# A change to a kernel

A Trainium2 kernel in raw Bass. Each change is traced through the code before it is run; then its result is given, and at the end why.

## The inputs

From the reference program:

~~~python
kernel_name = 'mk_gnn_resnorm_d4_gnn_r8_4a4dd9'
~~~

The reference program's inputs, by name, type and shape:

~~~text
x: float32 [6250, 128]
src: int32 [106250]
dst: int32 [106250]
edge_attr_64: float32 [106250, 64]
node_vec: float32 [6250]
L0_gnn_Wrel1: float32 [512, 128]
L0_gnn_brel1: float32 [512]
L0_gnn_Wroot1: float32 [512, 128]
L0_gnn_g1: float32 [512]
L0_gnn_b1: float32 [512]
L0_gnn_Wrel2: float32 [512, 512]
L0_gnn_brel2: float32 [512]
L0_gnn_Wroot2: float32 [512, 512]
L0_gnn_g2: float32 [512]
L0_gnn_b2: float32 [512]
L0_gnn_Wcls: float32 [128, 512]
L0_gnn_bcls: float32 [128]
L1_gnn_W1: float32 [128, 128]
L1_gnn_b1: float32 [128]
L1_gnn_W2: float32 [128, 128]
L3_gnn_Wl: float32 [128, 128]
L3_gnn_bl: float32 [128]
L3_gnn_Wr: float32 [128, 128]
L3_gnn_br: float32 [128]
L3_gnn_We: float32 [64, 128]
L3_gnn_att: float32 [4, 32]
L3_gnn_bias_out: float32 [128]
L3_gnn_gn_weight: float32 [128]
L3_gnn_gn_bias: float32 [128]
L3_gnn_gn_mean_scale: float32 [128]
~~~

## The kernel

This version passes the check below. Parts that the changes do not touch are left out, as marked.

~~~python
import concourse.bass as bass
from concourse import mybir
from contextlib import ExitStack
F32 = mybir.dt.float32
BF16 = mybir.dt.bfloat16
I32 = mybir.dt.int32
ALU = mybir.AluOpType
ACT = mybir.ActivationFunctionType
AX = mybir.AxisListType
N = 6250
E = 106250
F = 128
DH = 512
DE = 64
HEADS = 4
C = F // HEADS
FN = F + 1
FH = F + HEADS
P = 128
# ... lines 20 to 25 left out
U = 16
GS = 4
NG = U // GS
# ... lines 29 to 39 left out
FX = F + 2 * HEADS + DE
# ... lines 41 to 46 left out
W = 2 * F + 1
# ... lines 48 to 55 left out
class Memory:
    def __init__(self, nc, ctx):
        self.nc, self.ctx, self.sems = nc, ctx, []
# ... lines 59 to 63 left out
    def sb(self, name, shape, dt=F32):
        return self.ctx.enter_context(self.nc.sbuf_tensor(name, shape, dt))
    def bank(self, name):
        return self.ctx.enter_context(self.nc.psum_tensor(name, [P, 512], F32))
# ... lines 68 to 74 left out
def prepare(nc, g, a):
    with ExitStack() as ctx:
# ... lines 77 to 102 left out
        start_ps = m.bank("start_ps")
        tr_ps = [m.bank(f"tr_ps{i}") for i in range(2)]
# ... lines 105 to 123 left out
        with nc.Block() as block:
# ... lines 125 to 185 left out
            def _(s):
# ... lines 187 to 198 left out
                s.dma_start(g.T[:, :], g.trow[0:SPX].unsqueeze(0)).then_inc(s_Tl, 16)
# ... lines 200 to 216 left out
            def _(v):
# ... lines 218 to 234 left out
                for T in range(1, NT):
                    link(v.tensor_scalar(less[:, :], dst_f[:, :], float(T * P), 0.0, ALU.is_lt, ALU.add,
                                         accum_out=cnt[:, T - 1:T]))
# ... lines 238 to 243 left out
                for b in range(KB):
                    col = slice(b, b + 1)
# ... lines 246 to 279 left out
def max_pass(nc, g, tag, table, acc, clear=False):
    with ExitStack() as ctx:
        m = Memory(nc, ctx)
        ring = m.sb(f"ring{tag}", [P, U, W])
# ... lines 284 to 293 left out
        hotT = m.sb(f"hotT{tag}", [P, 2, GS * P], BF16)
# ... lines 295 to 300 left out
        msgT = [m.bank(f"msgT{tag}{i}") for i in range(2)]
        runT = [m.bank(f"runT{tag}{i}") for i in range(2)]
        sel = [m.bank(f"sel{tag}{i}") for i in range(2)]
        where = [m.bank(f"where{tag}{i}") for i in range(2)]
# ... lines 305 to 328 left out
        with nc.Block() as block:
            @block.gpsimd
            def _(p):
                if clear:
                    p.memset(zero[:, :], 0.0).then_inc(s_zero, 1)
                def body(it):
                    for k in range(U):
# ... lines 336 to 342 left out
                        p.indirect_dma_start(out=ring[:, k, :], out_offset=None, in_=table,
# ... lines 344 to 362 left out
            def _(s):
# ... lines 364 to 371 left out
                def places(turn, G, q):
# ... lines 373 to 381 left out
                    s.activation(hotT[:, q % 2, :], apart[:, :], ACT.Relu, scale=-1.0, bias=1.0).then_inc(s_hotT, 1)
# ... lines 383 to 386 left out
                def body(it):
                    for q in range(NG):
# ... lines 389 to 393 left out
                        for k in range(GS):
                            ins = s.activation(sgn[:, q % 2, k, :], ring[:, q * GS + k, F:2 * F], ACT.Copy,
# ... lines 396 to 405 left out
            def _(t):
# ... lines 407 to 428 left out
                def positions(G, q):
                    t.load(regs, g.T[0:1, bass.ds(G * GS, GS)])
                    T = [t.snap(r, min_val=0, max_val=NT - 1) for r in regs]
                    wait(t, s_hotT, G + 1)
                    wait(t, s_c, (G - 2) * NCH + 1)
                    for k in range(GS):
                        ins = t.matmul(where[q % 2][:, 3 * k:3 * k + 3], hotT[:, q % 2, k * P:(k + 1) * P],
                                       g.pos3.rearrange("p t i -> p (t i)")[:, bass.ds(T[k] * 3, 3)], start=True, stop=True)
# ... lines 437 to 453 left out
            def _(v):
# ... lines 455 to 463 left out
                def load_tiles(G):
                    v.load(aregs, g.T[0:1, bass.ds(G * GS, GS)])
# ... lines 466 to 474 left out
                def add(G, q, k, T):
# ... lines 476 to 478 left out
                    to = acc[:, bass.ds(T[k] * P, P)]
                    v.tensor_tensor(to, to, sel[q % 2][:, k * P:(k + 1) * P], ALU.add).then_inc(s_acc, 1)
                def message(G, q, k):
# ... lines 482 to 485 left out
                    ins = v.scalar_tensor_tensor(
                        out=msg[:, q % 2, k, :], in0=ring[:, q * GS + k, 0:F], scalar=w2[:, q % 2, k:k + 1],
# ... lines 488 to 490 left out
                def step(it, q, last=0):
# ... lines 492 to 494 left out
                    at = lambda lag: (G - lag, (q - lag) % NG)
                    new, adds, msgs = on(0), on(4), on(1)
                    if adds:
                        A = [v.snap(r, min_val=0, max_val=NT - 1) for r in aregs]
                        for k in range(GS):
                            add(*at(4), k, A)
# ... lines 501 to 504 left out
                    if on(2):
                        scan(*at(2), it if q >= 2 else it - 1, ((q - 2) % NG) // 2)
                    if on(3):
                        load_tiles(G - 3)
                    if new:
# ... lines 510 to 515 left out
                        poss = ring[:, q * GS:(q + 1) * GS, 2 * F]
# ... lines 517 to 523 left out
                    if msgs:
                        message(*at(1), 0)
                        message(*at(1), 1)
# ... lines 527 to 529 left out
                    if msgs:
                        message(*at(1), 2)
                        message(*at(1), 3)
# ... lines 533 to 551 left out
        self.eng, self.sem, self.base, self.per, self.n = eng, sem, it * per, per, 0
# ... lines 553 to 576 left out
HT = -(-ET // NTP)
def layer0(nc, g, a, tag, first, second):
    with ExitStack() as ctx:
        m = Memory(nc, ctx)
        KD = DH // P
        sb = lambda name, shape: m.sb(name + tag, shape)
# ... lines 583 to 600 left out
        tr = [m.bank(f"tr{tag}{j}") for j in range(2)]
        big = [m.bank(f"big{tag}{j}") for j in range(2)]
        small = [m.bank(f"small{tag}{j}") for j in range(2)]
        s_w = m.sem("s_w" + tag)
# ... lines 605 to 628 left out
        with nc.Block() as block:
            @block.sync
            def _(s):
                for to, of in loads:
                    s.dma_start(to, of).then_inc(s_w, 16)
                def body(it):
                    for j in range(2):
                        T = it * 2 + j
                        if first:
                            act.wait(s, it, "h1T", j)
                            s.dma_start(g.hT[bass.ds(T * P, P), :], hT[0][:, j, :]).then_inc(s_store[j], 16)
                            act.wait(s, it, "hr", j)
                            for q in range(KD):
                                s.dma_start(g.hq[q][bass.ds(T * P, P), 0:F], hr[:, j, q * F:(q + 1) * F]
                                            ).then_inc(s_store[j], 16)
                        if second:
                            if not isinstance(it, int):
                                pe.wait(s, it - 1, "h2", j)
                            s.dma_start(hT[0][:, j, :], g.hT[bass.ds(T * P, P), :]).then_inc(s_load[j], 16)
                            s.dma_start(agg2[:, j, :].rearrange("p (q n) -> p q n", q=KD),
                                        g.agg2[:, :, bass.ds(T * P, P)].rearrange("q p n -> p q n")
# ... lines 650 to 698 left out
            def _(t):
                t.wait_ge(s_w, 16 * len(loads))
# ... lines 701 to 753 left out
            def _(v):
                v.wait_ge(s_w, 16 * len(loads))
# ... lines 756 to 811 left out
def first_layer(nc, g, a):
# ... lines 813 to 815 left out
    with ExitStack() as ctx:
# ... lines 817 to 834 left out
        tr = [m.bank(f"trb{j}") for j in range(2)]
        big = [m.bank(f"bigb{j}") for j in range(2)]
        small = [m.bank(f"smallb{j}") for j in range(2)]
        s_w, s_chain, s_go = m.sem("s_wb"), m.sem("s_chainb"), m.sem("s_gob")
# ... lines 839 to 855 left out
        with nc.Block() as block:
# ... lines 857 to 868 left out
            def _(s):
                for to, of in loads:
                    s.dma_start(to, of).then_inc(s_w, 16)
# ... lines 872 to 881 left out
            def _(s):
                s.wait_ge(s_w, 16 * len(loads))
# ... lines 884 to 921 left out
            def _(t):
                t.wait_ge(s_w, 16 * len(loads))
# ... lines 924 to 973 left out
            def _(v):
                v.wait_ge(s_w, 16 * len(loads))
                def body(it):
                    ch = Chain(v, s_chain, it, LINKS)
                    counted = [0]
                    def count(n):
                        for c in range(counted[0], counted[0] + n):
# ... lines 981 to 990 left out
                            if k == HT - 1:
# ... lines 992 to 994 left out
                                at = bass.ds((it * 2 + i) * HT, HT)
# ... lines 996 to 998 left out
                                v.tensor_tensor(move[:, :], move[:, :], g.other[:, at], ALU.bitwise_and).then_inc(s_cv, 1)
                                v.wait_ge(s_cv, (it * 2 + i) * 4 + 3)
                                v.tensor_tensor(place[:, i, :], g.place[:, at], move[:, :], ALU.bitwise_xor).then_inc(s_cv, 1)
# ... lines 1002 to 1074 left out
def all_have_equal(nc, g):
    CH = 512
    chunks = [(lo, min(CH, N - lo)) for lo in range(0, N, CH)]
    with ExitStack() as ctx:
# ... lines 1079 to 1083 left out
        shown = [m.bank(f"shown{i}") for i in range(2)]
# ... lines 1085 to 1107 left out
def sum_pass(nc, g, tag, table, acc):
    with ExitStack() as ctx:
        m = Memory(nc, ctx)
        ring = m.sb(f"ring{tag}", [P, U, FN])
        idx = m.sb(f"idx{tag}", [P, U], I32)
        hot = m.sb(f"hot{tag}", [P, NG, GS, P])
        sel = [[m.bank(f"sel{tag}{i}{j}") for j in range(2)] for i in range(2)]
# ... lines 1115 to 1119 left out
        with nc.Block() as block:
            @block.gpsimd
            def _(p):
                p.memset(ring[:, :, :], 1.0).then_inc(s_one, 1)
                p.wait_ge(s_one, 1)
                def body(it):
                    for k in range(U):
# ... lines 1127 to 1133 left out
                        p.indirect_dma_start(out=ring[:, k, 0:F], out_offset=None, in_=table,
# ... lines 1135 to 1138 left out
            def _(t):
                t.wait_ge(s_one, 1)
                def body(it):
                    for q in range(NG):
# ... lines 1143 to 1146 left out
                        for k in range(GS):
                            ins = t.matmul(sel[q % 2][k // 2][:, (k % 2) * FN:(k % 2 + 1) * FN], hot[:, q, k, :],
                                           ring[:, q * GS + k, :], start=True, stop=True)
# ... lines 1150 to 1152 left out
            def _(v):
# ... lines 1154 to 1160 left out
                def add(G, q):
                    v.load(regs, g.T[0:1, bass.ds(G * GS, GS)])
                    T = [v.snap(r, min_val=0, max_val=NT - 1) for r in regs]
                    wait(v, s_sel, G + 1)
                    for k in range(GS):
                        wait(v, s_acc, G * GS + k)
                        to = acc[:, bass.ds(T[k] * FN, FN)]
# ... lines 1168 to 1201 left out
def scatter_pass(nc, g):
    HP = U * P // 2
    with ExitStack() as ctx:
# ... lines 1205 to 1208 left out
        hotT = m.sb("hotT2", [P, 2, GS * P])
        same = m.sb("same2", [P, 2, GS, P])
# ... lines 1211 to 1213 left out
        before = m.sb("before2", [P, GS])
# ... lines 1215 to 1219 left out
        vps = [m.bank(f"vps2{i}") for i in range(2)]
        sps = [m.bank(f"sps2{i}") for i in range(2)]
# ... lines 1222 to 1235 left out
        with nc.Block() as block:
# ... lines 1237 to 1263 left out
            def _(s):
# ... lines 1265 to 1267 left out
                def body(it):
                    for h in range(2):
                        if not isinstance(it, int):
                            s.wait_ge(s_same, it * NG - NG + 2 * h + 2)
                        at = bass.ds(it * (U * P) + h * HP, HP)
                        s.dma_start(dstb[:, h, :], g.drelflat[at].partition_broadcast(P)).then_inc(s_b[h], 16)
                        s.dma_start(srcb[:, h, :], g.srcflat[at].partition_broadcast(P)).then_inc(s_b[h], 16)
# ... lines 1275 to 1292 left out
            def _(t):
# ... lines 1294 to 1302 left out
                def body(it):
                    for q in range(NG):
                        G = it * NG + q
                        t.load(regs, g.T[0:1, bass.ds(G * GS, GS)])
                        T = [t.snap(r, min_val=0, max_val=NT - 1) for r in regs]
                        wait(t, s_hot, G + 1)
                        wait(t, s_vc, G - 1)
                        for k in range(GS):
                            ins = t.matmul(vps[q % 2][:, k * F:(k + 1) * F], hotT[:, q % 2, k * P:(k + 1) * P],
                                           g.xflat[:, bass.ds(T[k] * F, F)], start=True, stop=True)
# ... lines 1313 to 1318 left out
            def _(v):
# ... lines 1320 to 1322 left out
                def body(it):
                    for q in range(NG):
# ... lines 1325 to 1330 left out
                        v.tensor_scalar(hotT[:, q % 2, :], dstb[:, h, off:off + GS * P], g.iota_p[:, :], None,
# ... lines 1332 to 1373 left out
def dense_tables(nc, g, a):
    with ExitStack() as ctx:
# ... lines 1376 to 1389 left out
        first, after = m.sb("first_t", [P, KB]), m.sb("after_t", [P, KB])
# ... lines 1391 to 1393 left out
        tr = [m.bank(f"trt{i}") for i in range(2)]
        badp = m.bank("badp")
# ... lines 1396 to 1494 left out
def dense_sum(nc, g):
# ... lines 1496 to 1500 left out
    with ExitStack() as ctx:
# ... lines 1502 to 1510 left out
        ps = [m.bank(f"pss{i}") for i in range(BANKS)]
# ... lines 1512 to 1516 left out
        with nc.Block() as block:
# ... lines 1518 to 1525 left out
            def _(t):
                t.wait_ge(s_x, SPLIT)
                def tile(S, b, k):
                    wait(t, s_add, S - BANKS + 1)
                    for T in range(NT):
                        ins = t.matmul(ps[b * WC + k][:, 0:3 * F + 1], mat[:, b, T, k * P:(k + 1) * P],
                                       x3[:, T, 0:3 * F + 1], start=T == 0, stop=T == NT - 1)
# ... lines 1533 to 1552 left out
            def _(v):
# ... lines 1554 to 1560 left out
                for c in range(NT // part):
                    at = slice(c * part, (c + 1) * part)
                    r = rest[:, c % 2, :, :]
                    hi, mid, lo = (x3[:, at, i * F:(i + 1) * F] for i in range(3))
                    link(v.tensor_copy(hi, x2[:, at, :]))
                    v.wait_ge(s_x, n)
                    link(v.tensor_tensor(r, x2[:, at, :], hi, ALU.subtract))
# ... lines 1568 to 1611 left out
def dense_pass(nc, g):
# ... lines 1613 to 1616 left out
    with ExitStack() as ctx:
# ... lines 1618 to 1622 left out
        ps = [m.bank(f"psd{i}") for i in range(4)]
        s_x, s_ld, s_pe, s_add = m.sem("s_xd"), [m.sem(f"s_ldd{i}") for i in range(2)], m.sem("s_ped"), m.sem("s_addd")
        tmp = m.sb("tmpd", [P, 4, F])
        with nc.Block() as block:
# ... lines 1627 to 1645 left out
            def _(t):
                t.wait_ge(s_x, 4 * NT // part)
                def tile(S, b, k):
                    wait(t, s_add, S - 3)
                    for T in range(NT):
                        ins = t.matmul(ps[k][:, 0:3 * F], mat[:, b, T, k * P:(k + 1) * P],
                                       x3[:, T, :, :].rearrange("p i f -> p (i f)"), start=T == 0, stop=T == NT - 1)
# ... lines 1653 to 1662 left out
            def _(v):
# ... lines 1664 to 1668 left out
                for c in range(NT // part):
                    at = slice(c * part, (c + 1) * part)
                    r = rest[:, c % 2, :, :]
                    link(v.tensor_copy(x3[:, at, 0, :], g.x[:, at, :]))
                    v.wait_ge(s_x, n)
                    link(v.tensor_tensor(r, g.x[:, at, :], x3[:, at, 0, :], ALU.subtract))
                    v.wait_ge(s_x, n)
                    link(v.tensor_copy(x3[:, at, 1, :], r))
                    v.wait_ge(s_x, n)
                    link(v.tensor_tensor(x3[:, at, 2, :], r, x3[:, at, 1, :], ALU.subtract))
# ... lines 1679 to 1705 left out
def layer3_nodes(nc, g, a):
    with ExitStack() as ctx:
# ... lines 1708 to 1713 left out
        tr = [m.bank(f"tr3{j}") for j in range(2)]
        lr = [m.bank(f"lr3{j}") for j in range(2)]
        s_w = m.sem("s_w3")
# ... lines 1717 to 1720 left out
        with nc.Block() as block:
            @block.sync
            def _(s):
                for c, (w, b) in enumerate((("L3_gnn_Wl", "L3_gnn_bl"), ("L3_gnn_Wr", "L3_gnn_br"))):
                    s.dma_start(wlr[:, c, :], a[w][:, :]).then_inc(s_w, 16)
                    s.dma_start(bias[:, c, :], a[b].partition_broadcast(P)).then_inc(s_w, 16)
# ... lines 1727 to 1736 left out
            @block.scalar
            def _(s):
                def body(it):
                    for j in range(2):
                        if not isinstance(it, int):
                            pe.wait(s, it - 1, "xT", j)
                        s.activation(xs[:, j, :], g.xflat[:, bass.ds((it * 2 + j) * F, F)], ACT.Copy).then_inc(act.sem, 1)
                    for j in range(2):
                        pe.wait(s, it, "xT", j)
                        s.activation(xT[:, j, :], tr[j][:, 0:P], ACT.Copy).then_inc(act.sem, 1)
                turns(s, body, HALF_TILES)
            @block.tensor
            def _(t):
                t.wait_ge(s_w, 64)
                def body(it):
                    for j in range(2):
                        act.wait(t, it, "xs", j)
                        t.transpose(tr[j][:, 0:P], xs[:, j, :], g.ident[:, :]).then_inc(pe.sem, 1)
                    for j in range(2):
                        act.wait(t, it, "xT", j)
                        if not isinstance(it, int):
                            dve.wait(t, it - 1, "xr", j)
                        t.matmul(lr[j][:, 0:2 * F], xT[:, j, :], wlr[:, :, :].rearrange("p c f -> p (c f)"),
                                 start=True, stop=True).then_inc(pe.sem, 1)
                turns(t, body, HALF_TILES)
            @block.vector
            def _(v):
                v.wait_ge(s_w, 64)
                def part(it, j, i):
                    return g.xr3[:, bass.ds((it * 2 + j) * 3 * F + i * F, F)]
                def body(it):
                    J = range(2)
                    for j in J:
                        pe.wait(v, it, "lr", j)
                        if not isinstance(it, int):
                            v.wait_ge(s_store[j], it * 32)
                        v.tensor_tensor(xl[:, j, :], lr[j][:, 0:F], bias[:, 0, :], ALU.add).then_inc(dve.sem, 1)
                    for j in J:
                        v.tensor_tensor(xr[:, j, :], lr[j][:, F:2 * F], bias[:, 1, :], ALU.add).then_inc(dve.sem, 1)
                    for j in J:
                        dve.wait(v, it, "xr", j)
                        v.tensor_copy(part(it, j, 0), xr[:, j, :]).then_inc(dve.sem, 1)
                    for j in J:
                        dve.wait(v, it, "hi", j)
                        v.tensor_tensor(rest[:, j, :], xr[:, j, :], part(it, j, 0), ALU.subtract).then_inc(dve.sem, 1)
                    for j in J:
                        dve.wait(v, it, "rest", j)
                        v.tensor_copy(part(it, j, 1), rest[:, j, :]).then_inc(dve.sem, 1)
                    for j in J:
                        dve.wait(v, it, "mid", j)
                        v.tensor_tensor(part(it, j, 2), rest[:, j, :], part(it, j, 1), ALU.subtract).then_inc(dve.sem, 1)
                turns(v, body, HALF_TILES)
def score_pass(nc, g, a):
    HP = 2 * GS * P
    with ExitStack() as ctx:
        m = Memory(nc, ctx)
# ... lines 1793 to 1806 stand in the diff
        s_ea = [m.sem(f"s_ea3{i}") for i in range(NG)]
        s_rows = [m.sem(f"s_rows3{i}") for i in range(NG)]
        s_apart = m.sem("s_apart3")
        s_hotT = m.sem("s_hotT3")
        s_z = m.sem("s_z3")
        s_zd = m.sem("s_zd3")
        s_lk = m.sem("s_lk3")
        s_w = m.sem("s_wt3")
        s_sc = m.sem("s_sc3")
        s_go = m.sem("s_go3")
        s_idx = m.sem("s_idx3")
        def slot(it, q):
            return it * (NG3 // NG) + q // NG
        with nc.Block() as block:
            @block.gpsimd
            def _(p):
                def body(it):
                    for q in range(NG3):
                        G, c = it * NG3 + q, q % NG
                        if q % NG == 0:
                            p.wait_ge(s_idx, it * 2 + q // NG + 1)
                            p.sem_inc(s_go, 1)
                        if not (isinstance(it, int) and q < NG):
                            p.wait_ge(s_zd, G - NG + 1)
                            p.sem_inc(s_go, 1)
                            p.wait_ge(s_rows[c], 16 * slot(it, q))
                            p.sem_inc(s_go, 1)
                        for k in range(GS):
                            p.indirect_dma_start(out=ring[:, c, k, :], out_offset=None, in_=g.xl_rows[0:N, :],
                                                 in_offset=bass.IndirectOffsetOnAxis(ap=idx[:, q * GS + k:q * GS + k + 1], axis=0)
                                                 ).then_inc(s_g[c], 16)
                turns(p, body, TURNS3)
            @block.sync
            def _(s):
                regs = [s.alloc_register(f"t3{j}") for j in range(GS)]
                def keep(it, q):
                    s.wait_ge(s_g[q % NG], 64 * (slot(it, q) + 1))
                    s.dma_start(g.rows[bass.ds((it * NG3 + q) * GS, GS), :, :].rearrange("k e f -> e k f"),
                                ring[:, q % NG, :, :]).then_inc(s_rows[q % NG], 16)
                def body(it):
                    first = isinstance(it, int)
                    for q in range(NG3):
                        G, c = it * NG3 + q, q % NG
                        if q % 2 == 0:
                            h = q // 2 % 2
                            wait(s, s_apart, G - 2)
                            s.dma_start(dstb[:, h, :], g.drelflat[bass.ds(G * (GS * P), HP)].partition_broadcast(P)
                                        ).then_inc(s_b[h], 16)
                        s.load(regs, g.t[0:1, bass.ds(G * GS, GS)])
# ... lines 1856 to 1862 stand in the diff
                turns(s, body, TURNS3)
                keep(TURNS3 - 1, NG3 - 1)
                for c in range(NG):
                    s.wait_ge(s_rows[c], 16 * TURNS3 * (NG3 // NG))
            @block.scalar
            def _(s):
                s.wait_ge(s_ini, 1)
                def body(it):
                    for q in range(NG3):
                        G, c = it * NG3 + q, q % 2
                        h, off = q // 2 % 2, (q % 2) * GS * P
                        if q % 2 == 0:
                            s.wait_ge(s_b[h], 16 * (it * (NG3 // 4) + q // 4 + 1))
                        wait(s, s_hotT, G)
                        s.activation(apartT[:, :], dstb[:, h, off:off + GS * P], ACT.Abs, bias=nodes[:, :]
                                     ).then_inc(s_apart, 1)
                        wait(s, s_z, G - 1)
                        wait(s, s_apart, G + 1)
                        s.activation(hotT[:, c, :], apartT[:, :], ACT.Relu, scale=-1.0, bias=1.0).then_inc(s_hotT, 1)
                turns(s, body, TURNS3)
            @block.tensor
            def _(t):
                regs = [t.alloc_register(f"v3{j}") for j in range(GS)]
                def body(it):
                    for q in range(NG3):
                        G, c, b = it * NG3 + q, q % NG, q % 2
                        t.load(regs, g.T[0:1, bass.ds(G * GS, GS)])
                        T = [t.snap(r, min_val=0, max_val=NT - 1) for r in regs]
# ... lines 1891 to 1902 stand in the diff
            def _(v):
                v.tensor_scalar(nodes[:, :], g.iota_p[:, :], -1.0, None, ALU.mult).then_inc(s_ini, 1)
                v.tensor_copy(idx[:, :], g.src_f[:, 0:U3]).then_inc(s_idx, 2)
                def next_indices(it, h):
                    v.tensor_copy(idx[:, h * U3 // 2:(h + 1) * U3 // 2],
                                  g.src_f[:, bass.ds((it + 1) * U3 + h * U3 // 2, U3 // 2)]).then_inc(s_idx, 1)
                def heads(it, q):
                    G = it * NG3 + q
                    wait(v, s_w, G + 1)
                    to = g.score[:, :].rearrange("p (c h j) -> p c h j", h=HEADS, j=BLK)[:, GS * q:GS * (q + 1), :, bass.ds(it, 1)]
                    v.tensor_reduce(to.rearrange("p c h o -> p c (h o)"),
                                    weighted[:, q % 2, :].rearrange("p (k h c) -> p k h c", h=HEADS, c=C), AX.X, ALU.add
                                    ).then_inc(s_sc, 1)
                def step(it, q, new=True):
                    G, c, b = it * NG3 + q, q % NG, q % 2
                    first = isinstance(it, int) and it == 0
                    old = not (first and q < 1)
                    if new:
# ... lines 1921 to 1928 stand in the diff
                        heads(it if q else it - 1, (q - 1) % NG3)
                    if new:
                        wait(v, s_zd, G + 1)
                        wait(v, s_w, G - 1)
                        v.scalar_tensor_tensor(out=leaky[:, b, :], in0=z[:, b, :], scalar=0.2, in1=z[:, b, :],
                                               op0=ALU.mult, op1=ALU.max).then_inc(s_lk, 1)
                    if new:
                        wait(v, s_lk, G + 1)
                        wait(v, s_sc, G - 1)
                        v.tensor_tensor(weighted[:, b, :].rearrange("p (k f) -> p k f", k=GS),
                                        leaky[:, b, :].rearrange("p (k f) -> p k f", k=GS), bc_mid(g.att[:, :], GS),
                                        ALU.mult).then_inc(s_w, 1)
                def body(it):
                    for q in range(NG3):
                        step(it, q)
                turns(v, body, TURNS3)
                step(TURNS3, 0, False)
def segment_weights(nc, g):
    with ExitStack() as ctx:
        m = Memory(nc, ctx)
        reset = m.sb("reset6", [HJ, LEN + 1])
        early, late = m.sb("early6", [HJ, LEN]), m.sb("late6", [HJ, LEN])
        S = m.sb("S6", [HJ, LEN])
        run = m.sb("run6", [HJ, LEN])
        top = m.sb("top6", [HJ, LEN])
        four = m.sb("four6", [HJ, 4])
        row = m.sb("row6", [1, 4, HEADS, BLK])
        lim = m.sb("lim6", [1, 2, 2, HEADS, BLK])
        carry = m.sb("carry6", [1, 2, HEADS, BLK])
        bound = m.sb("bound6", [HJ, 2])
        inS = [m.bank(f"inS6{i}") for i in range(2)]
        outE = [m.bank(f"outE6{i}") for i in range(2)]
        outM = [m.bank(f"outM6{i}") for i in range(2)]
        small = m.bank("small6")
        s_rst, s_ini = m.sem("s_rst6"), m.sem("s_ini6")
        s_in, s_S = m.sem("s_in6"), m.sem("s_S6")
        s_v, s_four, s_carry = m.sem("s_v6"), m.sem("s_four6"), m.sem("s_carry6")
        s_fr = m.sem("s_fr6")
        s_ex = m.sem("s_ex6")
        s_out, s_keep, s_end = m.sem("s_out6"), m.sem("s_keep6"), m.sem("s_end6")
        Q = U3 // 4
        marks = {}
        exm = g.exm[:, :].rearrange("p (c s h j) -> p c s h j", s=2, h=HEADS, j=BLK)
        with nc.Block() as block:
            @block.vector
            def _(v):
                ch = Chain(v, s_v, 0, 0)
                ch.link(v.memset(reset[:, LEN:LEN + 1], -BIG))
                ch.link(v.memset(early[:, 0:1], BIG))
                ch.link(v.memset(late[:, LEN - 1:LEN], BIG))
                ch.link(v.memset(lim[:, :, :, :, :], -BIG))
                v.wait_ge(s_rst, 16 * HEADS)
                inner = reset[:, 1:LEN]
                ch.link(v.tensor_tensor_scan(early[:, 1:LEN], inner, inner, BIG, ALU.min, ALU.min))
                ch.link(v.tensor_tensor_scan(late[:, 0:LEN - 1][:, ::-1], inner[:, ::-1], inner[:, ::-1], BIG, ALU.min, ALU.min))
# ... lines 1984 to 1995 left out
                L, B = slice(0, BLK - 1), slice(1, BLK)
# ... lines 1997 to 2014 left out
                for b in range(Q):
                    part = slice(b * 4 * P, (b + 1) * 4 * P)
# ... lines 2017 to 2068 left out
def weighted_pass(nc, g, a):
    with ExitStack() as ctx:
# ... lines 2071 to 2074 left out
        ops = [[m.bank(f"ops4{i}{j}") for j in range(2)] for i in range(2)]
# ... lines 2076 to 2086 left out
        with nc.Block() as block:
# ... lines 2088 to 2144 left out
            def _(v):
# ... lines 2146 to 2148 left out
                def add(G, q):
                    v.load(regs, g.T[0:1, bass.ds(G * GS, GS)])
                    T = [v.snap(r, min_val=0, max_val=NT - 1) for r in regs]
                    wait(v, s_o, G + 1)
                    for k in range(GS):
                        wait(v, s_out, G * GS + k)
                        to = g.out[:, bass.ds(T[k] * FX, FX)]
# ... lines 2156 to 2168 left out
def node_tail(nc, g, a):
    GT = 4
# ... lines 2171 to 2173 left out
    with ExitStack() as ctx:
        m = Memory(nc, ctx)
        rdeg, none = m.sb("rdeg", [P, NTP]), m.sb("none", [P, NTP])
        lT = m.sb("lT", [DE, 2, GT * P])
# ... lines 2178 to 2184 left out
        tr = [m.bank(f"trl{j}") for j in range(2)]
        zp = [m.bank(f"zl{j}") for j in range(2)]
        mp, vp = m.bank("mpn"), m.bank("vpn")
# ... lines 2188 to 2202 left out
        with nc.Block() as block:
            @block.vector
            def _(v):
# ... lines 2206 to 2209 left out
                v.tensor_tensor(es, es, bc_last(rdeg[:, :], DE), ALU.mult).then_inc(s_es, 1)
# ... lines 2211 to 2217 left out
                for i, (lo, w) in enumerate(groups):
                    v.wait_ge(s_x0, i + 1)
                    v.wait_ge(s_zp, i + 1)
                    v.tensor_tensor(flat(zf, lo, w), zp[i % 2][:, 0:w * F], flat(g.xr, lo, w), ALU.add).then_inc(s_z, 1)
# ... lines 2222 to 2253 left out
                    v.tensor_tensor(flat(zf, lo, w), flat(zf, lo, w), part[:, i % 2, 0:w * F], ALU.add).then_inc(s_o, 1)
                def over_tiles(bank):
                    return bank[:, :].rearrange("p (k f) -> p f k", f=F)
                v.wait_ge(s_mp, 1)
                ch.link(v.tensor_reduce(total[:, :], over_tiles(mp), AX.X, ALU.add))
                ch.link(v.scalar_tensor_tensor(out=shift[:, :], in0=total[:, :], scalar=1.0 / N,
                                               in1=g.vec["bias_out"][:, :], op0=ALU.mult, op1=ALU.add))
                ch.link(v.tensor_tensor(shift[:, :], shift[:, :], g.vec["gn_mean_scale"][:, :], ALU.mult))
                ch.link(v.tensor_tensor(shift[:, :], shift[:, :], g.vec["bias_out"][:, :], ALU.subtract))
                for i, (lo, w) in enumerate(groups):
                    rows = flat(zf, lo, w).rearrange("p (t f) -> p t f", f=F)
                    v.wait_ge(s_o, i + 1)
                    v.tensor_tensor(rows, rows, bc_mid(shift[:, :], w), ALU.subtract).then_inc(s_dev, 1)
                v.wait_ge(s_vq, n)
                ch.link(v.tensor_reduce(total[:, :], over_tiles(vp), AX.X, ALU.add))
                ch.link(v.tensor_scalar(scale[:, :], total[:, :], 1.0 / N, EPS, ALU.mult, ALU.add))
                marks["gvar"] = ch.n
                v.wait_ge(s_groot, 1)
                ch.link(v.reciprocal(scale[:, :], scale[:, :]))
                ch.link(v.tensor_tensor(scale[:, :], scale[:, :], g.vec["gn_weight"][:, :], ALU.mult))
                def scaled(i):
                    lo, w = groups[i]
                    rows = flat(zf, lo, w).rearrange("p (t f) -> p t f", f=F)
                    v.wait_ge(s_dev, i + 1)
                    v.tensor_tensor(rows, rows, bc_mid(scale[:, :], w), ALU.mult).then_inc(s_sc, 1)
                def residual(i):
                    lo, w = groups[i]
                    v.wait_ge(s_gb, i + 1)
                    v.scalar_tensor_tensor(out=flat(g.xflat, lo, w), in0=flat(zf, lo, w), scalar=0.0,
                                           in1=flat(g.xflat, lo, w), op0=ALU.max, op1=ALU.add).then_inc(s_xr, 1)
                    v.wait_ge(s_xr, 2 * i + 1)
                    v.tensor_reduce(neg[:, lo:lo + w], g.x[:, lo:lo + w, :], AX.X, ALU.add).then_inc(s_xr, 1)
                    v.wait_ge(s_xr, 2 * i + 2)
                    v.tensor_scalar(neg[:, lo:lo + w], neg[:, lo:lo + w], -1.0 / F, None, ALU.mult).then_inc(s_neg, 1)
                def spread(i):
                    lo, w = groups[i]
                    v.wait_ge(s_var, i + 1)
                    v.tensor_scalar(var[:, lo:lo + w], var[:, lo:lo + w], 1.0 / F, EPS, ALU.mult, ALU.add).then_inc(s_ve, 1)
                def normal(i):
                    lo, w = groups[i]
                    v.wait_ge(s_root, i + 1)
                    v.reciprocal(root[:, lo:lo + w], root[:, lo:lo + w]).then_inc(s_rec, 1)
                    v.wait_ge(s_rec, i + 1)
                    for k in range(w):
                        T = lo + k
                        ins = v.tensor_scalar(flat(g.xflat, T, 1), flat(g.xflat, T, 1), neg[:, T:T + 1], root[:, T:T + 1],
                                              ALU.add, ALU.mult)
                    ins.then_inc(s_fin, 1)
                for i in range(n + 3):
                    for lag, stage in ((0, scaled), (1, residual), (2, spread), (3, normal)):
                        if 0 <= i - lag < n:
                            stage(i - lag)
            @block.tensor
            def _(t):
                def product(i):
                    lo, w = groups[i]
# ... lines 2310 to 2316 stand in the diff
                for i, (lo, w) in enumerate(groups):
                    wait(t, s_lT, i - 1)
                    for k in range(w):
                        ins = t.transpose(tr[i % 2][0:DE, k * P:(k + 1) * P], es[:, lo + k, :], g.ident[:, :])
                    ins.then_inc(s_tr, 1)
                    if i:
                        product(i - 1)
                product(n - 1)
                for i in range(n - 1):
                    t.wait_ge(s_o, i + 1)
                    t.matmul(mp[:, :], g.ones[:, :], flat(zf, *groups[i]), start=i == 0, stop=False)
                t.wait_ge(s_o, n)
                t.matmul(mp[:, 0:F], g.valid[:, :], flat(zf, NT - 1, 1), start=False, stop=True).then_inc(s_mp, 1)
                for i in range(n - 1):
                    t.wait_ge(s_sq, i + 1)
                    t.matmul(vp[:, :], g.ones[:, :], part[:, i % 2, :], start=i == 0, stop=False).then_inc(s_vq, 1)
                t.wait_ge(s_sq, n)
                t.matmul(vp[:, 0:F], g.valid[:, :], part[:, (n - 1) % 2, 0:F], start=False, stop=True).then_inc(s_vq, 1)
            @block.scalar
            def _(e):
                for i, (lo, w) in enumerate(groups):
                    e.wait_ge(s_tr, i + 1)
                    wait(e, s_zp, i - 1)
                    e.activation(lT[:, i % 2, 0:w * P], tr[i % 2][0:DE, 0:w * P], ACT.Copy).then_inc(s_lT, 1)
                e.wait_ge(s_c, marks["over"])
                e.activation(sl[:, :], sl[:, :], ACT.Exp).then_inc(s_e, 1)
                e.activation(top[:, :], top[:, :], ACT.Exp).then_inc(s_e, 1)
                for i, (lo, w) in enumerate(groups):
                    e.wait_ge(s_dev, i + 1)
                    wait(e, s_vq, i - 1)
                    e.activation(part[:, i % 2, 0:w * F], flat(zf, lo, w), ACT.Square).then_inc(s_sq, 1)
                e.wait_ge(s_c, marks["gvar"])
                e.activation(scale[:, :], scale[:, :], ACT.Sqrt).then_inc(s_groot, 1)
                def roots(i):
                    lo, w = groups[i]
                    e.wait_ge(s_ve, i + 1)
                    e.activation(root[:, lo:lo + w], var[:, lo:lo + w], ACT.Sqrt).then_inc(s_root, 1)
                for i, (lo, w) in enumerate(groups):
                    e.wait_ge(s_neg, i + 1)
                    for k in range(w):
                        T = lo + k
                        ins = e.activation(part[:, i % 2, k * F:(k + 1) * F], flat(g.xflat, T, 1), ACT.Square,
                                           bias=neg[:, T:T + 1], accum_out=var[:, T:T + 1])
                    ins.then_inc(s_var, 1)
                    if i:
                        roots(i - 1)
                roots(n - 1)
            @block.gpsimd
            def _(p):
                def sums(i):
                    lo, w = groups[i]
                    p.tensor_tensor(flat(g.xr, lo, w), flat(g.xr, lo, w), flat(g.xl, lo, w), ALU.add).then_inc(s_x0, 1)
                p.wait_ge(g.s_early, 16 * 6)
                sums(0)
                sums(1)
                for i, (lo, w) in enumerate(groups):
                    p.wait_ge(s_lk, i + 1)
                    at = lk[:, i % 2, 0:w * F].rearrange("p (t f) -> p t f", f=F)
                    p.tensor_tensor(at, at, bc_mid(g.att[:, :], w), ALU.mult).then_inc(s_at, 1)
                    if i + 2 < n:
                        sums(i + 2)
                p.wait_ge(s_c, marks["share"])
                for i, (lo, w) in enumerate(groups):
                    wait(p, s_o, i - 1)
                    p.tensor_tensor(byhead(part[:, i % 2, 0:w * F]), byhead(flat(g.xl, lo, w)),
                                    bc_last(sl[:, lo * HEADS:(lo + w) * HEADS], C), ALU.mult).then_inc(s_b, 1)
                for i, (lo, w) in enumerate(groups):
                    p.wait_ge(s_sc, i + 1)
                    rows = flat(zf, lo, w).rearrange("p (t f) -> p t f", f=F)
                    p.tensor_tensor(rows, rows, bc_mid(g.vec["gn_bias"][:, :], w), ALU.add).then_inc(s_gb, 1)
            @block.sync
            def _(s):
                for i, (lo, w) in enumerate(groups):
                    s.wait_ge(s_fin, i + 1)
                    if lo + w <= NT - 1:
                        s.dma_start(out[lo * P:(lo + w) * P, :].rearrange("(t p) f -> p t f", p=P),
                                    g.x[:, lo:lo + w, :]).then_inc(s_st, 16)
                    else:
                        s.dma_start(out[(NT - 1) * P:N, :], g.x[0:N - (NT - 1) * P, NT - 1, :]).then_inc(s_st, 16)
                s.wait_ge(s_st, 16 * n)
# ... lines 2397 to 2410 stand in the diff
            with ExitStack() as cs:
                ms = Memory(nc, cs)
                g.score = ms.sb("score", [P, U3 * HJ])
                with ExitStack() as cr:
                    g.xr3 = Memory(nc, cr).sb("xr3", [P, NTP * 3 * F], BF16)
                    layer3_nodes(nc, g, a)
                    score_pass(nc, g, a)
                segment_weights(nc, g)
            g.out = me.sb("out3", [P, NTP * FX])
            g.xl, g.xr = me.sb("xln", [P, NTP * F]), me.sb("xrn", [P, NTP * F])
            g.vec = {n: me.sb("v" + n, [P, F]) for n in ("bias_out", "gn_weight", "gn_bias", "gn_mean_scale")}
            g.s_early = me.sem("s_early")
            weighted_pass(nc, g, a)
            node_tail(nc, g, a)
class Shared:
    pass
def build(nc, a):
    g = Shared()
    dram = lambda name, shape, dt=F32: nc.dram_tensor(name, shape, dt).ap()
    g.ct = dram("edge_rows", (ET, 4 * P), I32)
    g.d0row = dram("resets", (SPX, P))
    g.drelrow = dram("dst_in_tile", (SPX, P))
    g.srcrow = dram("src_rows", (SPX, P))
    g.drelhalf = dram("dst_in_tile_bf16", (SPX, P), BF16)
    g.drelhalfflat = g.drelhalf.rearrange("k e -> (k e)")
    g.d0flat, g.drelflat, g.srcflat = (r.rearrange("k e -> (k e)") for r in (g.d0row, g.drelrow, g.srcrow))
    g.trow = dram("node_tile_of_step", (KB * P,), I32)
    g.erow = dram("edge_tile_of_step", (KB * P,), I32)
    g.xp = dram("x_sign_pos", (NP, W))
    g.hq = [dram(f"h_sign_pos{q}", (NP, W)) for q in range(DH // F)]
    g.hT = dram("h_transposed", (NP, DH))
    g.agg2 = dram("agg2", (DH // F, P, NP))
    g.x2 = dram("x2", (NP, F))
    g.sums = [dram(f"sums{c}", (NP + P, F)) for c in range(CHAINS)]
    g.M = dram("edge_counts", (TURNS * P, PITCH), BF16)
    g.keyrow = dram("edge_keys", (KB * P + 2, P))
    g.xl_rows = dram("xl_rows", (NP, F))
    g.xr_rows = dram("xr_rows", (NP, F))
    g.rows = dram("xl_of_steps", (SPX, P, F))
    with ExitStack() as ctx:
        ctx.enter_context(nc.allow_non_contiguous_dma(reason="columns of positions and node tiles, a few thousand words"))
        m = Memory(nc, ctx)
        g.src_f = m.sb("src_f", [P, KB * P + U3])
        g.drel = m.sb("drel", [P, KB * P])
        g.endf = m.sb("endf", [P, KB * P])
        g.T = m.sb("T", [1, SPX], I32)
        g.t = m.sb("t", [1, SPX], I32)
        g.iota_n = m.sb("iota_n", [P, P])
        g.iota_p = m.sb("iota_p", [P, 1])
        g.valid = m.sb("valid", [P, P])
        g.ones = m.sb("ones", [P, P])
        g.ident = m.sb("ident", [P, P])
        g.lack = m.sb("lack_i", [P, 1], I32)
        g.deg = m.sb("deg", [P, NTP])
        g.x = m.sb("x_nodes", [P, NTP, F])
# ... lines 2466 to 2476 left out
                g.earlier = m0.sb("earlier", [P, 2 * P])
# ... lines 2478 to 2505 left out
def kernel(**inputs):
# ... lines 2507 to 2513 left out
    for name, v in inputs.items():
        v = np.asarray(v)
        if name in transposed:
            v, name = v.T, transposed[name]
        if name == "edge_attr_64":
            rows = np.zeros((ET * P, DE), v.dtype)
            rows[:E] = v
            rows = rows.reshape(ET, P, DE)
            layouts = {"ea": rows, "eaT": rows.transpose(0, 2, 1)}
# ... lines 2523 to 2533 left out
~~~

## The check

Each version is built for the chip and then run in the instruction-level simulator with its race detector on. The run must end, and the outputs must be finite and agree with the reference within bounds. A version can fail by a data race, a semaphore race, a deadlock, NaN or inf, wrong values, a read of memory that it has not written, or a refusal by the build. The simulator fills memory that was never written with NaN and refuses most reads of bytes that still belong to an earlier tile.

## Change 1, to the kernel above

~~~diff
--- before.py
+++ after.py
@@ -1793,14 +1793,16 @@
         ring = m.sb("ring3", [P, NG, GS, F])
         idx = m.sb("idx3", [P, U3], I32)
         dstb = m.sb("dstb3", [P, 2, HP])
-        eaT = m.sb("eaT3", [DE, NG, GS, P])
+        eaT = m.sb("eaT3", [2 * DE, NG, GS // 2, P])
         apartT = m.sb("apartT3", [P, GS * P])
         hotT = m.sb("hotT3", [P, 2, GS * P], BF16)
         z = m.sb("z3", [P, 2, GS * F])
         leaky = m.sb("leaky3", [P, 2, GS * F])
         weighted = m.sb("weighted3", [P, 2, GS * F])
         nodes = m.sb("minus_p3", [P, 1])
-        zps = [m.bank(f"zps3{i}") for i in range(2)]
+        zps = [ctx.enter_context(nc.psum_tensor(f"zps3{i}", [P, 2, 512], F32)) for i in range(2)]
+        def at_step(b, k):
+            return zps[b][:, k % 2, k // 2 * F:(k // 2 + 1) * F]
         s_ini = m.sem("s_ini3")
         s_g = [m.sem(f"s_g3{i}") for i in range(NG)]
         s_b = [m.sem(f"s_b3{i}") for i in range(2)]
@@ -1856,7 +1858,7 @@
                         t = [s.snap(r, min_val=0, max_val=ET - 1) for r in regs]
                         wait(s, s_z, G - NG + 1)
                         for k in range(GS):
-                            s.dma_start(eaT[:, c, k, :], a["eaT"][bass.ds(t[k], 1), :, :].rearrange("o p w -> p (o w)")
+                            s.dma_start(eaT[k % 2 * DE:(k % 2 + 1) * DE, c, k // 2, :], a["eaT"][bass.ds(t[k], 1), :, :].rearrange("o p w -> p (o w)")
                                         ).then_inc(s_ea[c], 16)
                         if not (first and q < 1):
                             keep(it if q else it - 1, (q - 1) % NG3)
@@ -1891,12 +1893,18 @@
                         wait(t, s_zd, G - 1)
                         t.wait_ge(s_ea[c], 64 * (slot(it, q) + 1))
                         wait(t, s_hotT, G + 1)
+                        def hot_rows(k, i):
+                            return t.matmul(at_step(b, k), hotT[:, b, k * P:(k + 1) * P],
+                                            g.xr3[:, bass.ds(T[k] * (3 * F) + i * F, F)],
+                                            start=k < 2 and i == 0, stop=k >= GS - 2 and i == 2)
+                        hot_rows(0, 0)
+                        hot_rows(1, 0)
                         for k in range(GS):
-                            zk = zps[b][:, k * F:(k + 1) * F]
-                            for i in range(3):
-                                t.matmul(zk, hotT[:, b, k * P:(k + 1) * P], g.xr3[:, bass.ds(T[k] * (3 * F) + i * F, F)],
-                                         start=i == 0, stop=False)
-                            ins = t.matmul(zk, eaT[:, c, k, :], g.We[:, :], start=False, stop=True)
+                            at = slice(k % 2 * DE, (k % 2 + 1) * DE)
+                            t.matmul(at_step(b, k), eaT[at, c, k // 2, :], g.We[at, :], start=False, stop=False)
+                        for k in range(GS):
+                            for i in range(1 if k < 2 else 0, 3):
+                                ins = hot_rows(k, i)
                         ins.then_inc(s_z, 1)
                 turns(t, body, TURNS3)
             @block.vector
@@ -1921,8 +1929,9 @@
                         wait(v, s_z, G + 1)
                         v.wait_ge(s_g[c], 64 * (slot(it, q) + 1))
                         wait(v, s_lk, G - 1)
-                        v.tensor_tensor(z[:, b, :], zps[b][:, :], ring[:, c, :, :].rearrange("p k f -> p (k f)"), ALU.add
-                                        ).then_inc(s_zd, 1)
+                        v.tensor_tensor(z[:, b, :].rearrange("p (k o f) -> p o k f", o=2, f=F),
+                                        zps[b][:, :, 0:GS // 2 * F].rearrange("p o (k f) -> p o k f", f=F),
+                                        ring[:, c, :, :].rearrange("p (k o) f -> p o k f", o=2), ALU.add).then_inc(s_zd, 1)
                         if q % NG == NG - 1:
                             next_indices(it, q // NG)
                     if old:
@@ -2310,7 +2319,7 @@
                     t.wait_ge(s_lT, i + 1)
                     wait(t, s_z, i - 1)
                     for k in range(w):
-                        ins = t.matmul(zp[i % 2][:, k * F:(k + 1) * F], lT[:, i % 2, k * P:(k + 1) * P], g.We[:, :],
+                        ins = t.matmul(zp[i % 2][:, k * F:(k + 1) * F], lT[:, i % 2, k * P:(k + 1) * P], g.We[0:DE, :],
                                        start=True, stop=True)
                     ins.then_inc(s_zp, 1)
                 t.wait_ge(s_es, 1)
@@ -2397,14 +2406,15 @@
 def layer3(nc, g, a):
     with ExitStack() as ctx:
         m = Memory(nc, ctx)
-        g.We, g.att = m.sb("We", [DE, F]), m.sb("att", [P, F])
+        g.We, g.att = m.sb("We", [2 * DE, F]), m.sb("att", [P, F])
         s_w = m.sem("s_we")
         with nc.Block() as block:
             @block.sync
             def _(s):
-                s.dma_start(g.We[:, :], a["L3_gnn_We"][:, :]).then_inc(s_w, 16)
+                for i in range(2):
+                    s.dma_start(g.We[i * DE:(i + 1) * DE, :], a["L3_gnn_We"][:, :]).then_inc(s_w, 16)
                 s.dma_start(g.att[:, :], a["L3_gnn_att"].rearrange("h c -> (h c)").partition_broadcast(P)).then_inc(s_w, 16)
-                s.wait_ge(s_w, 32)
+                s.wait_ge(s_w, 48)
         with ExitStack() as ce:
             me = Memory(nc, ce)
             g.exm = me.sb("exm", [P, U3 * 2 * HJ])
~~~

### Trace

1. The hunks, in order.
   - `eaT` goes from `[DE, NG, GS, P]` to `[2 * DE, NG, GS // 2, P]`. `zps` goes from two one-bank tensors to two `[P, 2, 512]` tensors, with a helper `at_step(b, k)`.
   - The sync queue's edge-attribute DMA writes partitions `k % 2 * DE` onwards, slot `c, k // 2`, and still increments `s_ea[c]` by 16.
   - The tensor queue gets a new matmul order, new start and stop flags, and edge matmuls that read `eaT[at, ...]` and `g.We[at, :]`. `s_z` moves to the last `hot_rows`.
   - The vector add reads `zps` and `ring` and writes `z` through 4-dim views. `s_zd` is unchanged.
   - `node_tail` reads `g.We[0:DE, :]`.
   - `layer3` makes `We` `[2 * DE, F]`, loads it twice, and waits for `s_w` at 48.

2. Space. `eaT` per partition was 4·4·128·4 = 8192 bytes and becomes 4·2·128·4 = 4096 bytes. `We` stays at 512 bytes per partition. SBUF use therefore falls. `zps` takes 2·4 KiB = 8 KiB per partition, which is four of eight PSUM banks, and the printed setup of `score_pass` allocates no other bank. Each row of 512 fp32 is exactly one bank.

3. Is every byte of `eaT` written before it is read? With `DE` = 64, k=0 writes partitions 0:64 of slot (c,0), k=1 writes 64:128 of (c,0), k=2 writes 0:64 of (c,1), and k=3 writes 64:128 of (c,1). The source view is `p (o w)` with shape 64 × 128, which equals the destination shape. The reader uses `at = slice(k % 2 * DE, ...)` with `c, k // 2`, so the step indices match. Four DMAs give 64 per group, and `t.wait_ge(s_ea[c], 64 * (slot(it, q) + 1))` asks for the full count.

4. Can a DMA overwrite `eaT` while a matmul still reads it? For G=4 the sync queue waits `wait(s, s_z, G - NG + 1)`, which is `s_z` ≥ 1, so group 0 is finished. `s_z` now sits on `hot_rows(3, 2)`, issued after all edge matmuls of the group. The Trainium skill's tensor engine page states that matmuls start and end in program order, row tiles included, so that increment covers the earlier edge reads. A middle group, G=9, waits for 6, meaning groups 0 to 5 are done; group 5 is the previous user of slot 1. This holds.

5. Accumulation flags, for one group with buffer b. `at_step` gives k=0 bank 0 columns 0:128, k=1 bank 1 columns 0:128, k=2 bank 0 columns 128:256, and k=3 bank 1 columns 128:256.
   - `hot_rows(0, 0)` has start=True, clears bank 0's bits and writes columns 0:128. `hot_rows(1, 0)` does the same in bank 1.
   - The edge matmuls have start=False. k=0 and k=1 find the bits set and add. k=2 and k=3 find the bits clear and overwrite.
   - The last loop runs i=1,2 for k=0 and k=1, then i=0,1,2 for k=2 and k=3. `start=k < 2 and i == 0` is false for all of these, so they all add.
   
   Each step gets three hot products and one edge product. Could one start wipe another group's bits? There is one start per bank, and it is the first write in that bank. The Trainium skill's PSUM page names this idiom (first_mm only on the first matmul, disjoint columns). The output covers all 128 partitions, so all quadrants are cleared. Stale columns 128:256 from group G-2 cannot leak in.

6. Stop flags. They are true at (2,2) for bank 0 and (3,2) for bank 1. Nothing is written to bank 0 after (2,2), nor to bank 1 after (3,2), until the next start. The columns of k=0 and k=1 carry no stop of their own, but last_mm has no effect on the data according to the PSUM page.

7. Do two row tiles meet in one bank? The skill warns that different row tiles writing one bank at the same time collide. Even k uses rows 0:64 and always bank 0. Odd k uses rows 64:128 and always bank 1. So the two concurrent tiles k=0 and k=1, or k=2 and k=3, write different banks, and k=0 with k=2 share both row tile and bank.
   The neighbours are full-height `hot_rows`: (0,0) and (1,0) before, (0,1) after. They need the same rows of the array as the edge tiles, and the skill's collision is stated for tiles of one tiling mode. It does not say that a change of mode collides.

8. Operand legality of the edge matmul. The stationary operand is `[64, 128]` fp32 starting at partition 0 or 64, and the moving operand `g.We[at, :]` is `[64, 128]` fp32 at the same start. Both starts are legal row positions, and the output starts at partition 0. The `hot_rows` operands are both bf16, `hotT` and `g.xr3`.

9. The vector add. `z[:, b, :]` as `p (k o f) -> p o k f` with o=2, f=128 gives k=2. Element (o,k) lies at step 2k+o, whose bank is o and whose column block is k, exactly `at_step`. `ring` as `p (k o) f -> p o k f` uses the same step number. All shapes are [128, 2, 2, 128].
   Is the rank legal? There are three free dims beside the partition, and `tensor_tensor` has three 3-D patterns; the partition count is carried separately. Only one input is in PSUM. One instruction may read several banks on trn2. Columns 256:512 are never written, and they are never read because of `0:GS // 2 * F`.

10. Order between the tensor and vector engines on `zps`. At G=2, `wait(t, s_zd, G - 1)` needs one add done, that of group 0, which read buffer 0. The add of G waits `wait(v, s_z, G + 1)`, covering both banks since `s_z` is last. While the add reads buffer 0's two banks, the next group writes buffer 1's two banks, so no bank is shared. The last group waits in the same way. `hotT` reuse still waits for `s_z` at G-1, after all hot reads.

11. `We`. Two DMAs write partitions 0:64 and 64:128 from the 64 × 128 input, and the third fills `att`. That makes 3·16 = 48, matching `s.wait_ge(s_w, 48)`; no intermediate wait is used. `node_tail` multiplies `lT` of `[DE, ...]` by `g.We[0:DE, :]`, so both sides have 64 partitions from 0. Whether the lines left out of `weighted_pass` read `g.We` is not visible.

12. Weighing. No certain fault was found. The riskiest new access is the edge matmul of k=2 and k=3 with start=False on columns not yet written in this group. It is closed by `start=k < 2 and i == 0` together with the bank-wide clear. Next comes row tile 64 into PSUM, closed by `zps[b][:, k % 2, ...]`. What remains open is the builder's acceptance of operands at partition 64 and of the 4-dim add. The forecast is that the version passes.

Verdict before the run: it passes the check (chance of passing: 88 in 100).

### Result

The version passed the check. It also gave the right result on a Trainium2 chip.

## Why change 1 passed

A near version failed with a data race:

~~~text
PsumBankConflict: PSUM bank conflict (core 0): PE WRITE(zps30) and the earlier PE WRITE(zps30) both use PSUM bank 0, partitions 0-31, and nothing orders them: the earlier instruction is PE instruction #9681 and engine PE is only synchronized with PE instructions through #9679. PSUM collision: two Tensor Engine matmuls from different row tiles (stationary operands at SBUF partitions 0 and 64, tiling mode 64x128) write the same PSUM bank quadrant (partitions 0-127 and 0-127) without ordering. The PE array runs different row tiles of one tiling mode concurrently; on trn2 this is NRT error 1004 (PSUM_COLLISION) at 4 or more fp32 columns per matmul and silently wrong sums at 1-2 columns.
[cut]
~~~

From that version to this one:

~~~diff
--- before.py
+++ after.py
@@ -1801,5 +1801,7 @@
         weighted = m.sb("weighted3", [P, 2, GS * F])
         nodes = m.sb("minus_p3", [P, 1])
-        zps = [m.bank(f"zps3{i}") for i in range(2)]
+        zps = [ctx.enter_context(nc.psum_tensor(f"zps3{i}", [P, 2, 512], F32)) for i in range(2)]
+        def at_step(b, k):
+            return zps[b][:, k % 2, k // 2 * F:(k // 2 + 1) * F]
         s_ini = m.sem("s_ini3")
         s_g = [m.sem(f"s_g3{i}") for i in range(NG)]
@@ -1893,13 +1895,14 @@
                         wait(t, s_hotT, G + 1)
                         def hot_rows(k, i):
-                            return t.matmul(zps[b][:, k * F:(k + 1) * F], hotT[:, b, k * P:(k + 1) * P],
+                            return t.matmul(at_step(b, k), hotT[:, b, k * P:(k + 1) * P],
                                             g.xr3[:, bass.ds(T[k] * (3 * F) + i * F, F)],
-                                            start=k == 0 and i == 0, stop=k == GS - 1 and i == 2)
+                                            start=k < 2 and i == 0, stop=k >= GS - 2 and i == 2)
                         hot_rows(0, 0)
+                        hot_rows(1, 0)
                         for k in range(GS):
                             at = slice(k % 2 * DE, (k % 2 + 1) * DE)
-                            t.matmul(zps[b][:, k * F:(k + 1) * F], eaT[at, c, k // 2, :], g.We[at, :], start=False, stop=False)
+                            t.matmul(at_step(b, k), eaT[at, c, k // 2, :], g.We[at, :], start=False, stop=False)
                         for k in range(GS):
-                            for i in range(0 if k else 1, 3):
+                            for i in range(1 if k < 2 else 0, 3):
                                 ins = hot_rows(k, i)
                         ins.then_inc(s_z, 1)
@@ -1927,6 +1930,7 @@
                         v.wait_ge(s_g[c], 64 * (slot(it, q) + 1))
                         wait(v, s_lk, G - 1)
-                        v.tensor_tensor(z[:, b, :], zps[b][:, :], ring[:, c, :, :].rearrange("p k f -> p (k f)"), ALU.add
-                                        ).then_inc(s_zd, 1)
+                        v.tensor_tensor(z[:, b, :].rearrange("p (k o f) -> p o k f", o=2, f=F),
+                                        zps[b][:, :, 0:GS // 2 * F].rearrange("p o (k f) -> p o k f", f=F),
+                                        ring[:, c, :, :].rearrange("p (k o) f -> p o k f", o=2), ALU.add).then_inc(s_zd, 1)
                         if q % NG == NG - 1:
                             next_indices(it, q // NG)
~~~

The edge matmuls still contract over 64 rows, but now with operands at partition 0 for even `k` and 64 for odd `k`, so neighbouring ones come from different row tiles. The riskiest place is where they write. `zps[b][:, k % 2, k // 2 * F:(k // 2 + 1) * F]` sends even steps to the first bank of the buffer and odd steps to the second, so each row tile has its own bank.

The near version wrote `zps[b][:, k * F:(k + 1) * F]`, with `zps` one bank per buffer. Steps 0 and 1 then wrote one bank from partitions 0 and 64, and the message names that: "stationary operands at SBUF partitions 0 and 64, tiling mode 64x128", in bank 0 of `zps30`.

The deciding rule is stated by the message and by the Trainium skill's PSUM page: different row tiles must not write one bank quadrant at once. Disjoint columns do not help.

With two banks, two starts are needed. `start=k < 2 and i == 0` gives one clear per bank, before any other write there in the group; later products add or, on clear columns, overwrite. The 4-dim add reads one bank after the other and puts each step's sums in that step's place in `z`.

The trace in hindsight. The forecast was right, and step 7 decided it: even `k` "always bank 0", odd `k` bank 1 of the buffer. Steps 5 and 9 close the flags and the read-back.



Step 7 left open whether a change from full-height `hot_rows` to 64-row tiles can collide. The simulator accepted it and the chip run gave the right result, with no general rule shown. The doubt in step 12 about operands at partition 64 and the 4-dim add is settled by the build. Step 11 noted, without leaning on it, that `weighted_pass` is partly left out; the pass shows no fault there.

To carry over. To carry over: when fp32 or bf16 matmuls are split into row tiles at partitions 0 and 64, check that the two tiles write different PSUM banks or quadrants, or that a wait or an explicit drain stands between them, and, where accumulations in one bank quadrant are interleaved, that it gets exactly one start, ahead of its other writes in the group, or (trn2 only) is set to zero first and gets no start.
